# A change to a kernel

A Trainium2 kernel in raw Bass. Each change is traced through the code before it is run; then its result is given, and at the end why.

## The inputs

From the reference program:

~~~python
kernel_name = 'mk_flamingo_gated_d2_seqx_r4_b9a48d'
~~~

The reference program's inputs, by name, type and shape:

~~~text
x: float32 [16, 112, 256]
ctx_1024: float32 [16, 375, 256]
g_xattn: float32 [2]
g_ffn: float32 [2]
L0_xattn_Wq: float32 [16, 256, 16]
L0_xattn_bq: float32 [16, 16]
L0_xattn_Wk: float32 [16, 256, 16]
L0_xattn_bk: float32 [16, 16]
L0_xattn_Wv: float32 [16, 256, 16]
L0_xattn_bv: float32 [16, 16]
L0_xattn_Wo: float32 [256, 256]
L0_xattn_bo: float32 [256]
L0_ffn_router_w: float32 [256, 14]
L0_ffn_rms_w: float32 [14, 256]
L0_ffn_w1: float32 [14, 256, 512]
L0_ffn_w2: float32 [14, 512, 256]
L0_ffn_rms_w_s: float32 [2, 256]
L0_ffn_w1_s: float32 [2, 256, 512]
L0_ffn_w2_s: float32 [2, 512, 256]
L1_xattn_Wq: float32 [256, 256]
L1_xattn_bq: float32 [256]
L1_xattn_Wk: float32 [256, 256]
L1_xattn_bk: float32 [256]
L1_xattn_Wv: float32 [256, 256]
L1_xattn_bv: float32 [256]
L1_xattn_Wo: float32 [256, 256]
L1_xattn_bo: float32 [256]
L1_ffn_router_w: float32 [4, 256]
L1_ffn_rn_g: float32 [256]
L1_ffn_rn_b: float32 [256]
L1_ffn_w1: float32 [4, 256, 512]
L1_ffn_ln_g: float32 [4, 512]
L1_ffn_ln_b: float32 [4, 512]
L1_ffn_w2: float32 [4, 512, 256]
L1_ffn_on_g: float32 [256]
L1_ffn_on_b: float32 [256]
~~~

## The kernel

This version passes the check below. Parts that the changes do not touch are left out, as marked.

~~~python
from contextlib import ExitStack
import concourse.bass as bass
from concourse import mybir
ALU = mybir.AluOpType
ACT = mybir.ActivationFunctionType
AX = mybir.AxisListType.X
# ... lines 7 to 12 stand in the diff
KD = D // P
H, DH = 16, 16
N = B * T
GB = 4
# ... lines 17 to 20 left out
E0, E0S, E1 = 14, 2, 4
QW = 2 * T
# ... lines 23 to 28 stand in the diff
        return
    engine.wait_ge(sem, value)
# ... lines 31 to 37 left out
class Core:
    def __init__(self, nc, ctx):
# ... lines 40 to 46 stand in the diff
        self.g_x = self.sb("g_x", [P, 2], F32)
        self.g_f = self.sb("g_f", [P, 2], F32)
# ... lines 49 to 52 left out
        self.gate = self.sb("gate", [T, 2, B], F32)
        self.pos = self.sb("pos", [T, 2, B], mybir.dt.int32)
        self.rstd2 = self.sb("rstd2", [T, B], F32)
        self.ps = ctx.enter_context(nc.psum_tensor("ps", [P, 8, 512], F32))
    def sb(self, name, shape, dt, ctx=None):
        return (ctx or self.ctx).enter_context(self.nc.sbuf_tensor(name, shape, dt))
    def sem(self, name):
        self.sems.append(self.nc.alloc_semaphore(name=name))
        return self.sems[-1]
# ... lines 62 to 66 left out
def setup(nc, k, x, g_xattn, g_ffn):
    x_in, g_in, id_zero, id_done, tanh_done = (k.sem("setup_" + s) for s in
                                               ("x_in", "g_in", "id_zero", "id_done", "tanh"))
    with nc.Block() as block:
        @block.sync
        def _(sp):
            sp.dma_start(k.xs[:], x.rearrange("b t d -> t b d")).then_inc(x_in, 16)
# ... lines 74 to 77 left out
        def _(pool):
            nc.gpsimd.memset(k.ident[:], 0.0).then_inc(id_zero, 1)
            pool.wait_ge(id_zero, 1)
            nc.gpsimd.affine_select(out=k.ident[:], in_=k.ident[:], compare_op=ALU.not_equal, fill=1.0,
                                    base=0, pattern=[[-1, P]], channel_multiplier=1).then_inc(id_done, 1)
# ... lines 83 to 89 left out
def normalise(nc, k, name, rms=None, again=None):
    stats_done, var_done, root_done, rstd_done, xn_done, full, hi_done, lo_done, sq_done, sq_root, r_done, aux = (
        k.sem(f"{name}_{s}") for s in ("stats", "var", "root", "rstd", "xn", "full", "hi", "lo", "sq",
                                       "sqroot", "r", "aux"))
    with ExitStack() as ctx:
# ... lines 95 to 100 left out
        with nc.Block() as block:
            @block.vector
            def _(dve):
                nc.vector.memset(eps[:, 0:1], LN_EPS).then_inc(eps_set, 1)
                nc.vector.memset(eps[:, 1:2], RMS_EPS).then_inc(eps_set, 1)
                for b in range(B):
                    nc.vector.bn_stats(stats[:, b, :], k.xs[:, b, :]).then_inc(stats_done, 1)
# ... lines 108 to 138 left out
            def _(act):
# ... lines 140 to 142 left out
                if rms:
# ... lines 144 to 150 left out
                    nc.scalar.activation(rms[1][:], sums[:], ACT.Sqrt, bias=eps[:, 1:2],
                                         scale=1.0 / D).then_inc(sq_root, 1)
# ... lines 153 to 202 left out
        self.b, self.half, self.odd = b, half, odd
# ... lines 204 to 211 left out
def l0_attention(nc, k, ctxT, Wq, bq, Wk, bk, Wv, bv, Wo, bo, xd):
    with ExitStack() as ctx:
        sb = lambda name, shape, dt: k.sb("a0_" + name, shape, dt, ctx)
        sem = lambda name: k.sem("a0_" + name)
# ... lines 216 to 218 left out
        pair = sb("pair", [P, 2], F32)
# ... lines 220 to 227 left out
        with nc.Block() as block:
            @block.sync
            def _(sp):
# ... lines 231 to 233 left out
                for g in range(NG):
                    rows = slice(GB * g, GB * (g + 1))
                    sp.wait_ge(q_lo, (g + 1) * KD * 2)
                    for jj in range(JJ):
                        for a, part in ((0, 0), (1, 0), (2, 1)):
                            sp.dma_start(stkQ[32 * a:32 * a + 32, rows, :, jj, :],
                                         QS[32 * jj:32 * jj + 32, part, rows].rearrange("p b t h q -> p b t (h q)")).then_inc(q_in, 16)
                sp.wait_ge(q_in, NG * 3 * JJ * 16)
            @block.vector
            def _(dve):
                nc.vector.tensor_reduce(pair[:], k.ident[:].rearrange("p (h two d) -> p two h d", two=2, d=DH),
                                        mybir.AxisListType.XY, ALU.add).then_inc(pair_sum, 1)
                dve.wait_ge(pair_sum, 1)
                nc.vector.tensor_scalar(pair[:], pair[:], DH ** -0.5, None, ALU.mult).then_inc(pair_done, 1)
# ... lines 248 to 251 left out
                for g in range(NG):
                    rows = slice(GB * g, GB * (g + 1))
                    dve.wait_ge(q_copied, KD * (g + 1))
                    for t in range(KD):
                        q = qf[:, t, g * GT:(g + 1) * GT].rearrange("p (b q) -> p b q", q=T)
                        for h in range(2):
                            n = (g * KD + t) * 2 + h
                            nc.vector.tensor_scalar(QS[:, 0, rows, t, h, :], q, pair[:, h:h + 1], None, ALU.mult).then_inc(q_hi, 1)
                            dve.wait_ge(q_hi, n + 1)
                            nc.vector.scalar_tensor_tensor(QS[:, 1, rows, t, h, :], q, pair[:, h:h + 1],
                                                           QS[:, 0, rows, t, h, :], ALU.mult, ALU.subtract).then_inc(q_lo, 1)
# ... lines 263 to 295 left out
        mx = sb("mx", [T, 2, H], F32)
        cneg = sb("cneg", [HH, 2, 2, 2, T], BF16)
        oT = sb("oT", [P, T], F32)
# ... lines 299 to 304 stand in the diff
        psMX = k.ps[:, 4:6, :]
        psPV = k.ps[:, 6, 0:T]
# ... lines 307 to 310 left out
        one_set, ones_in, v_ones, passed, zero_set = sem("oneset"), sem("onesin"), sem("vones"), sem("passed"), sem("zeroset")
        ctx_in = [sem(f"ctxin{i}") for i in range(2)]
        k_sp, k_pool = ([sem(f"kin{q}{i}") for i in range(4)] for q in ("sp", "pool"))
# ... lines 314 to 335 left out
        with nc.Block() as block:
            @block.sync
            def _(sp):
# ... lines 339 to 347 stand in the diff
                    sp.sem_inc(passed, 1)
                    sp.dma_start(ctxF[:, l.odd], ctxT[bass.ds(l.b, 1)].rearrange("b (t p) s -> p (b t) s", p=P))\
                        .then_inc(ctx_in[l.odd], 16)
                def place_maxima(n, half):
                    sp.wait_ge(turn_free, 2 * n.b + half + 1)
                    for part in range(2):
                        sp.dma_start(stkQ[96 + part:97 + part, bass.ds(n.b, 1), half].rearrange("o b j (h q) -> o (b j h) q", q=T),
# ... lines 355 to 456 left out
            def _(act):
                act.wait_ge(v_ones, 1)
                def emit(p, b, n, w, x, l):
                    for s in range(NJ):
                        row, g = (p, 2 + s // 2) if s < 4 else (b, s // 2 - 2)
                        if row is not None and s % 2 == 0:
                            act.wait_ge(pv_full, row.b * NH + g + 1)
                            nc.scalar.activation(oT[:], psPV, ACT.Copy).then_inc(o_copied, 1)
                        if w is not None and s % 2 == 0:
# ... lines 466 to 473 left out
                            else:
# ... lines 475 to 477 left out
                                nc.scalar.activation(V[:, w.slot, c0:c0 + nc_, :, 0:DH],
                                                     psP[:C, 0:nc_ * D].rearrange("p (c h d) -> p c h d", c=nc_, d=DH),
                                                     ACT.Copy).then_inc(v_free, 1)
# ... lines 481 to 484 left out
                        if s == 1:
                            for row in x:
                                act.wait_ge(ctx_in[row.odd], row.half * 16 + 16)
                                at_least(act, proj_full, row.b * TASKS - 2 * TASKS + TASKS)
                                nc.scalar.activation(ctxH[:, row.odd], ctxF[:, row.odd], ACT.Copy).then_inc(ctx_hi, 1)
                run(act, emit)
# ... lines 491 to 496 stand in the diff
                def emit(p, b, n, w, x, l):
# ... lines 498 to 509 left out
            def _(dve):
# ... lines 511 to 523 left out
                def finish(b, g):
# ... lines 525 to 527 left out
                    nc.vector.tensor_tensor(
                        attn[:, bass.ds(b.b, 1), g * QH * DH:(g + 1) * QH * DH].rearrange("p o (h d) -> p (o h) d", d=DH),
                        psO[:, :, 0:DH], rden[:, g % 2, :].unsqueeze(2).broadcast_to([T, QH, DH]), ALU.mult).then_inc(o_free, 1)
                def emit(p, b, n, w, x, l):
                    for s in range(NJ):
# ... lines 533 to 541 left out
                        if w is not None and s in (1, 3):
                            i = s // 2
                            dve.wait_ge(k_hi, w.b * KD + i + 1)
                            nc.vector.scalar_tensor_tensor(KS[:, w.odd, 1, i, :], psP[:, :S], bias[:, 1, i:i + 1],
                                                           KS[:, w.odd, 0, i, :], ALU.add, ALU.subtract).then_inc(k_free, 1)
                run(dve, emit)
        output_projection(nc, k, "a0", attn, bias[:, 2, :], wo, bo_b, ctx)
def output_projection(nc, k, name, attn, bv, wo, bo_b, ctx):
    aT = [k.sb(f"{name}_aT_{p}", [P, 2, KD, GT], BF16, ctx) for p in ("hi", "lo")]
    t_full, hi_done, lo_done, y_full, y_used, sum_done = (
# ... lines 552 to 606 left out
    def link(ins):
        count[0] += 1
        ins.then_inc(sem, 1)
        engine.wait_ge(sem, count[0])
# ... lines 611 to 620 left out
def route(nc, k, name, router_dram, E, gate, eps, factor, ctx, rms=None, affine=None):
    EP = max(E, 8)
    sb = lambda n_, shape, dt: k.sb(f"{name}_r_{n_}", shape, dt, ctx)
    sem = lambda n_: k.sem(f"{name}_r_{n_}")
# ... lines 625 to 627 left out
    iota_i, iota = sb("iotai", [T, EP], mybir.dt.int32), sb("iota", [T, EP], F32)
# ... lines 629 to 634 left out
        sem(s) for s in ("in", "iota", "parts", "sumsfull", "full", "expready", "exp", "step"))
    over = lambda ap: ap.unsqueeze(2).broadcast_to([T, B, EP])
    logits = k.ps[:T, 0, 0:B * E].rearrange("p (b e) -> p b e", e=E)
    with nc.Block() as block:
# ... lines 639 to 661 left out
        def _(dve):
# ... lines 663 to 667 left out
            if affine:
                scale, offset, rstd = affine
# ... lines 670 to 705 left out
            link(tt(red[:], m8[:, :, 0], m8[:, :, 1], ALU.add))
            link(ts(red[:], red[:], eps, None, ALU.add))
            link(nc.vector.reciprocal(red[:], red[:]))
            link(ts(red[:], red[:], factor, None, ALU.mult))
            for i in range(2):
                link(tt(pick[:, i], iota[:].unsqueeze(1).broadcast_to([T, B, EP]), over(idxf[:, :, i]), ALU.is_equal))
                link(tt(pick[:, i], pick[:, i], over(m8[:, :, i]), ALU.mult))
            link(tt(pick[:, 0], pick[:, 0], pick[:, 1], ALU.add))
            link(tt(gate[:, :, 0:E], pick[:, 0, :, 0:E], over_e(red[:]), ALU.mult))
SLOT_S = E0
class Load:
    def __init__(self, n, shared, e, slot):
        self.n, self.shared, self.e, self.slot = n, shared, e, slot
        self.scale = E0 + e if shared else e
# ... lines 720 to 723 left out
class Unit0:
    def __init__(self, u):
        self.u, self.odd = u, u % 2
        self.shared = u // SH if u < 2 * SH else None
        self.block = u - 2 * SH if self.shared is None else None
        self.part = u % SH if self.shared is not None else None
# ... lines 730 to 736 stand in the diff
        E = E0
        w1 = [sb(f"w1{p}", [P, E0 + 1, KD, HID], BF16) for p in ("hi", "lo")]
# ... lines 739 to 743 left out
        xg = sb("xg", [P, 3, D], F32)
# ... lines 745 to 748 left out
        yo = sb("yo", [P, 3, D], F32)
# ... lines 750 to 754 left out
        iota_i = sb("iotai", [T, 2 * E + NBLK], mybir.dt.int32)
        iota = sb("iota", [T, 2 * E + NBLK], F32)
        tri = sb("tri", [T, T], F32)
        trib = sb("trib", [T, 2, T], BF16)
        L, EX, tmp = (xg[:T, i, 0:B * E].rearrange("p (b e) -> p b e", e=E) for i in range(3))
        pick = sb("pick", [T, 2, B, E], F32)
        Mb = sb("Mb", [T, B + 1, E], BF16)
        top, gate = sb("top", [T, 2, B], F32), k.gate
        red, red2 = sb("red", [T, B], F32), sb("red2", [T, B], F32)
        cnt, nblk, incl, base = (sb(n_, [T, E], F32) for n_ in ("cnt", "nblk", "incl", "base"))
        cmp = yo[:T].rearrange("p i d -> p (i d)")
        ones_e = sb("ones", [T, E], F32)
        posf, pos = sb("posf", [T, 2, B], F32), k.pos
        bexf, bexp = sb("bexf", [1, NBLK], F32), sb("bexp", [1, NBLK], mybir.dt.int32)
        LOADS = l0_loads()
        units = [Unit0(u) for u in range(UNITS)]
# ... lines 771 to 777 stand in the diff
            sem(s) for s in ("rwin", "rin", "made", "tri", "w1hi", "w1lo", "w2hi", "w2lo", "epsset", "stats", "var", "root",
                             "step", "xndve", "xnact", "xfull", "xhi", "xlo", "rp", "logits", "expready", "exp", "mb",
                             "rank", "pos", "bexp", "scattered", "tfull", "thi", "tlo", "upfull", "act", "hhi", "hlo",
# ... lines 781 to 783 left out
        iota_e, iota_c, iota_b = iota[:, 0:E], iota[:, E:2 * E], iota[:, 2 * E:]
        logits = k.ps[:T, 6, 0:B * E].rearrange("p (b e) -> p b e", e=E)
        rank = k.ps[:T, 7, 0:(B + 1) * E].rearrange("p (b e) -> p b e", e=E)
        over_e = lambda ap: ap.unsqueeze(2).broadcast_to([T, B, E])
        RANK_AT = 3
        SCATTER_FROM, SCATTERS = 9, 5
        XG_AHEAD = 3
# ... lines 791 to 798 left out
        with nc.Block() as block:
            @block.sync
            def _(sp):
# ... lines 802 to 811 left out
                        sp.wait_ge(w2_lo, l.n - NRAW + 1)
                    sp.dma_start(raw2[:, i], s2[l.e].rearrange("(t p) n -> p t n", p=P)).then_inc(w_in2[i], 16)
# ... lines 814 to 830 stand in the diff
                nc.gpsimd.iota(iota_i[:, E:2 * E], pattern=[[P, E]], base=0, channel_multiplier=0).then_inc(made, 1)
                nc.gpsimd.iota(iota_i[:, 2 * E:], pattern=[[1, NBLK]], base=0, channel_multiplier=0).then_inc(made, 1)
                nc.gpsimd.memset(tri[:], 1.0).then_inc(tri_done, 1)
                pool.wait_ge(tri_done, 1)
                nc.gpsimd.affine_select(out=tri[:], in_=tri[:], compare_op=ALU.is_gt, fill=0.0, base=0,
                                        pattern=[[1, T]], channel_multiplier=-1).then_inc(tri_done, 1)
                def split2(l):
                    i = l.n % NRAW
                    pool.wait_ge(w_in2[i], 16 * (l.n // NRAW + 1))
                    pool.wait_ge(w2_hi, l.n + 1)
# ... lines 841 to 860 stand in the diff
                    pe.wait_ge(xn_dve, (g + 1) * GB // 2)
# ... lines 862 to 865 left out
                    for i in range(GB):
                        for t in range(KD):
                            last = nc.tensor.transpose(k.ps[:, bank + t, i * T:(i + 1) * T],
                                                       k.xn[:, GB * g + i, t * P:(t + 1) * P], k.ident[:T, :T])
# ... lines 870 to 885 left out
                def turned(s):
                    b = s.block
                    pe.wait_ge(xg_in[b % 3], 16 * (b // 3 + 1))
                    at_least(pe, t_lo, b - 1)
                    for t in range(KD):
                        last = nc.tensor.transpose(k.ps[:, 6 + s.odd, t * P:(t + 1) * P], xg[:, b % 3, t * P:(t + 1) * P], k.ident[:])
                    last.then_inc(t_full, 1)
# ... lines 893 to 944 left out
            def _(act):
                act.wait_ge(var_done, B)
# ... lines 947 to 951 left out
                for b in range(0, B, 2):
                    nc.scalar.activation(k.xn[:, b, :], k.xs[:, b, :], ACT.Identity, bias=nmean[:, b:b + 1],
                                         scale=sc[:, b:b + 1]).then_inc(xn_act, 1)
                act.wait_ge(rw_in, 32)
                def split1(l):
# ... lines 957 to 960 left out
                    for t in range(KD):
                        nc.scalar.activation(w1[0][:, l.slot, t, :], raw1[:, i, t, :], ACT.Copy,
                                             scale=rw[:, l.scale, t:t + 1]).then_inc(w1_hi, 1)
                def high2(l):
                    i = l.n % NRAW
                    act.wait_ge(w_in2[i], 16 * (l.n // NRAW + 1))
                    nc.scalar.activation(w2[0][:, l.slot], raw2[:, i], ACT.Copy).then_inc(w2_hi, 1)
                split1(LOADS[0])
                high2(LOADS[0])
                for g in range(NG):
                    act.wait_ge(x_full, g + 1)
                    bank = 2 * (g % 2)
                    nc.scalar.activation(k.xT[0][:, :, cols(g)], k.ps[:, bank:bank + 2, :GT], ACT.Copy).then_inc(x_hi, 1)
# ... lines 974 to 978 left out
                def x_high(s):
                    act.wait_ge(t_full, s.block + 1)
                    at_least(act, up_full, s.u - 1)
                    nc.scalar.activation(xgT[0][:, s.odd], k.ps[:, 6 + s.odd, 0:KD * P].rearrange("p (t n) -> p t n", t=KD),
                                         ACT.Copy).then_inc(t_hi, 1)
                def silu(s):
# ... lines 985 to 988 left out
                    else:
                        nc.scalar.activation(hf[:].rearrange("p (o n) -> p o n", o=2), k.ps[:, 2 * s.odd:2 * s.odd + 2, 0:2 * QW],
# ... lines 991 to 999 stand in the diff
                        x_high(t)
# ... lines 1001 to 1012 left out
            def _(dve):
                link = linker(dve, step)
                tt, ts, stt = nc.vector.tensor_tensor, nc.vector.tensor_scalar, nc.vector.scalar_tensor_tensor
                nc.vector.memset(eps[:, 0:1], LN_EPS).then_inc(eps_set, 1)
                nc.vector.memset(eps[:, 1:2], RMS_EPS).then_inc(eps_set, 1)
                for b in range(B):
                    nc.vector.bn_stats(stats[:, b, :], k.xs[:, b, :]).then_inc(st_done, 1)
                for b in range(B):
                    dve.wait_ge(st_done, b + 1)
                    nc.vector.bn_aggr(k.mv[:, b, :], stats[:, b, :]).then_inc(var_done, 1)
                dve.wait_ge(made, 3)
                nc.vector.tensor_copy(iota[:], iota_i[:]).then_inc(made, 1)
# ... lines 1025 to 1032 left out
                dve.wait_ge(var_done, B)
# ... lines 1034 to 1039 left out
                stt(nmean[:], k.mv[:, :, 0], -1.0, sc[:], ALU.mult, ALU.mult).then_inc(norm_done, 1)
                for b in range(1, B, 2):
                    ts(k.xn[:, b, :], k.xs[:, b, :], k.mv[:, b, 0:1], sc[:, b:b + 1], ALU.subtract, ALU.mult).then_inc(xn_dve, 1)
# ... lines 1043 to 1057 left out
                def split2(l):
                    i = l.n % NRAW
                    dve.wait_ge(w_in2[i], 16 * (l.n // NRAW + 1))
                    dve.wait_ge(y_full, SH)
                    nc.vector.tensor_copy(w2[0][:, l.slot], raw2[:, i]).then_inc(last_hi, 1)
                    dve.wait_ge(last_hi, 1)
                    tt(w2[1][:, l.slot], raw2[:, i], w2[0][:, l.slot], ALU.subtract).then_inc(last_lo, 1)
                def choose():
# ... lines 1066 to 1070 left out
                    for i in range(2):
                        if i == 0:
                            link(ts(pick[:, 0], L, 0.0, None, ALU.is_equal))
                        else:
                            dve.wait_ge(exp_done, 1)
                            link(stt(L, pick[:, 0], -1e30, L, ALU.mult, ALU.add))
                            link(nc.vector.reduce_max(top[:, 1, :], L, AX))
                            link(tt(pick[:, 1], L, over_e(top[:, 1, :]), ALU.is_equal))
                        link(tt(tmp, pick[:, i], iota_e.unsqueeze(1).broadcast_to([T, B, E]), ALU.mult))
                        link(nc.vector.reduce_max(red[:], tmp, AX))
                        link(tt(pick[:, i], tmp, over_e(red[:]), ALU.is_equal))
                    tt(Mb[:, 0:B, :], pick[:, 0], pick[:, 1], ALU.add).then_inc(mb_done, 1)
                    link(tt(tmp, pick[:, 1], EX, ALU.mult))
                    link(nc.vector.reduce_sum(top[:, 1, :], tmp, AX))
                    link(nc.vector.reduce_sum(red[:], EX, AX))
                    link(stt(red[:], red[:], L0_GATE_EPS, top[:, 1, :], ALU.mult, ALU.add))
# ... lines 1087 to 1093 stand in the diff
                    grid = cmp[:, 0:E * E].rearrange("p (e j) -> p e j", j=E)
                    link(tt(grid, cnt[:].unsqueeze(2).broadcast_to([T, E, E]), iota_c.unsqueeze(1).broadcast_to([T, E, E]), ALU.is_gt))
                    link(nc.vector.reduce_sum(nblk[:], grid, AX))
                    link(nc.vector.tensor_tensor_scan(incl[:], ones_e[:], nblk[:], 0.0, ALU.mult, ALU.add))
                    link(tt(base[:], incl[:], nblk[:], ALU.subtract))
                    link(ts(base[:], base[:], float(P), None, ALU.mult))
                    link(tt(tmp, rank[:, 0:B, :], base[:].unsqueeze(1).broadcast_to([T, B, E]), ALU.add))
# ... lines 1101 to 1103 left out
                    nc.vector.tensor_copy(pos[:], posf[:]).then_inc(pos_done, 1)
                    of = cmp[0:1, 0:NBLK * E].rearrange("p (i e) -> p i e", e=E)
                    link(tt(of, iota_b[0:1].unsqueeze(2).broadcast_to([1, NBLK, E]),
                            incl[0:1].unsqueeze(1).broadcast_to([1, NBLK, E]), ALU.is_ge))
# ... lines 1108 to 1120 left out
                def add_shared(s):
                    dve.wait_ge(y_full, s.u + 1)
                    for q in range(2):
                        b = 2 * s.part + q
                        at_least(dve, ys_used, B * s.shared)
                        stt(k.xs[:, b, :], k.ps[:T, 4 + s.odd, q * D:(q + 1) * D], k.tg_f[:T, 0:1], k.xs[:, b, :],
                            ALU.mult, ALU.add).then_inc(ys_used, 1)
# ... lines 1128 to 1130 left out
                for s in range(-2, UNITS):
# ... lines 1132 to 1140 left out
                    if s == SH - 1:
                        split2(LOADS[-1])
# ... lines 1143 to 1147 left out
class Ready:
    def __init__(self, nc, k, ctx):
        sb = lambda name, shape, dt: k.sb("f1_" + name, shape, dt, ctx)
        self.w1 = [sb(f"w1{p}", [P, E1, KD, HID], BF16) for p in ("hi", "lo")]
        self.w2 = [sb(f"w2{p}", [P, E1, HM, D], BF16) for p in ("hi", "lo")]
        self.ln = sb("ln", [P, 2, E1, HM], F32)
# ... lines 1154 to 1160 stand in the diff
        NP = B // 2
        SCALE = D ** -0.5
# ... lines 1163 to 1170 left out
        W = [sb(f"W{p}", [P, KD, D + 1], BF16) for p in ("hi", "lo")]
        wcol = sb("wcol", [P, KD], F32)
# ... lines 1173 to 1179 stand in the diff
        mv3 = sb("mv3", [T, B, 2], F32)
        rstd3 = sb("rstd3", [T, B], F32)
# ... lines 1182 to 1201 left out
        r_in, vec_in, rt_done, rp_done, off_full, off_done, w_hi, w_lo, log_full, log_done, on_done = (
            sem(s) for s in ("rin", "vecin", "rtdone", "rpdone", "offfull", "offdone", "whi", "wlo", "logfull", "logdone", "ondone"))
# ... lines 1204 to 1223 stand in the diff
        batch = lambda b: 0 <= b < B
        pair = lambda p: 0 <= p < NP
        cols = lambda p: slice(2 * p * T, 2 * (p + 1) * T)
        two = lambda p: slice(2 * p, 2 * p + 2)
        in_pair = lambda b: slice((b % 2) * T, (b % 2 + 1) * T)
        ps_pair = lambda bank: k.ps[:, bank, 0:KD * 2 * T].rearrange("p (t q) -> p t q", t=KD)
        with nc.Block() as block:
            @block.sync
            def _(sp):
# ... lines 1233 to 1241 left out
                for b in range(B):
                    load(b)
                    if b == 2:
# ... lines 1245 to 1247 left out
                        for i, n in enumerate(("ln_g", "ln_b")):
                            sp.dma_start(f1.ln[:, i], a["F1_" + n]).then_inc(vec_in, 16)
                        for i, n in enumerate(("on_g", "on_b")):
                            sp.dma_start(f1.on[:, i, :], a["F1_" + n].partition_broadcast(T)).then_inc(vec_in, 16)
                    if 3 <= b < 3 + E1:
                        e = b - 3
                        sp.dma_start(raw1[:, e], a["F1_w1"][e].rearrange("(t p) n -> p t n", p=P)).then_inc(e_in[e], 16)
                        sp.dma_start(raw2[:, e], a["F1_w2"][e].rearrange("(t p) n -> p t n", p=P)).then_inc(e_in[e], 16)
# ... lines 1256 to 1273 stand in the diff
                        nc.gpsimd.tensor_tensor(k.rstd[:, two(p)], v2[:, two(p)], half[:], ALU.pow).then_inc(rstd_done, 1)
                    if i % 2 == 0 and pair((i - 2) // 2):
                        p = (i - 2) // 2
                        pool.wait_ge(v3_ready, p + 1)
                        nc.gpsimd.tensor_tensor(rstd3[:, two(p)], v3[:, two(p)], half[:], ALU.pow).then_inc(rstd3_done, 1)
                    b = i + 2
                    if batch(b):
# ... lines 1281 to 1283 left out
                        nc.gpsimd.tensor_tensor(k.xs[:, b, :], k.xs[:, b, :], cb[:], ALU.add).then_inc(cb_done, 1)
# ... lines 1285 to 1288 left out
                    if 0 <= n < 2 * E1:
                        pool.wait_ge(w_hi, n + 1)
                        if n % 2 == 0:
                            nc.gpsimd.tensor_tensor(f1.w1[1][:, n // 2], raw1[:, n // 2], f1.w1[0][:, n // 2], ALU.subtract).then_inc(w_lo, 1)
                        else:
                            nc.gpsimd.tensor_tensor(f1.w2[1][:, n // 2], raw2[:, n // 2], f1.w2[0][:, n // 2], ALU.subtract).then_inc(w_lo, 1)
                pool.wait_ge(w_lo, 2 * E1)
                pool.wait_ge(r2_ready, 1)
                nc.gpsimd.tensor_tensor(k.rstd2[:], v3[:], half[:, 0:1].broadcast_to([T, B]), ALU.pow).then_inc(r2_done, 1)
                pool.wait_ge(r2_done, 1)
            @block.tensor
            def _(pe):
# ... lines 1301 to 1326 left out
                def scores(b):
                    if b == 0:
                        pe.wait_ge(split_lo, 1)
                    pe.wait_ge(qk_lo, KD * (b // 2 + 1))
# ... lines 1331 to 1421 left out
            def _(act):
# ... lines 1423 to 1427 left out
                def normed(b, rstd, nm, ready, done):
                    act.wait_ge(ready, b // 2 + 1)
                    nc.scalar.activation(k.xn[:, b, :], k.xs[:, b, :], ACT.Identity, bias=nm[:, b:b + 1],
                                         scale=rstd[:, b:b + 1]).then_inc(done, 1)
# ... lines 1432 to 1449 left out
                for i in range(FIRST, LAST):
# ... lines 1451 to 1475 left out
                    if batch(i):
# ... lines 1477 to 1479 left out
                        nc.scalar.activation(pT[:, b % 2], k.ps[:C, PT, 0:SC * T].rearrange("p (c q) -> p c q", c=SC),
                                             ACT.Copy).then_inc(pt_copied, 1)
# ... lines 1482 to 1494 left out
                    if 0 <= n < 2 * E1:
                        act.wait_ge(e_in[n // 2], 32)
                        if n % 2 == 0:
                            nc.scalar.activation(f1.w1[0][:, n // 2], raw1[:, n // 2], ACT.Copy).then_inc(w_hi, 1)
                        else:
                            nc.scalar.activation(f1.w2[0][:, n // 2], raw2[:, n // 2], ACT.Copy).then_inc(w_hi, 1)
            @block.vector
            def _(dve):
                tt, ts, stt = nc.vector.tensor_tensor, nc.vector.tensor_scalar, nc.vector.scalar_tensor_tensor
                dve.wait_ge(b_in, 48)
                nc.vector.tensor_copy(wide[:, 0], bias[:, 0, :].unsqueeze(2).broadcast_to([P, KD, T])).then_inc(wide_set, 1)
                nc.vector.tensor_copy(wide[:, 1], bias[:, 2, :].unsqueeze(2).broadcast_to([P, KD, T])).then_inc(wide_set, 1)
                def weights():
# ... lines 1508 to 1512 left out
                    stt(A[1][:], k.ps[:, ST, :].rearrange("p (t n) -> p t n", t=KD), -SCALE, A[0][:],
                        ALU.mult, ALU.subtract).then_inc(split_lo, 1)
                    dve.wait_ge(split_hi, 2)
                    stt(V[1][:], k.ps[:, PT, :].rearrange("p (t n) -> p t n", t=KD), k.tg_x[:, 1:2], V[0][:],
# ... lines 1517 to 1522 left out
                    tt(cb[:], k.ps[:T, Y1, :D], bo_b[:], ALU.add).then_inc(wide_set, 1)
# ... lines 1524 to 1534 stand in the diff
                    if b % 2 == 1:
                        p = b // 2
                        dve.wait_ge(var_done, b + 1)
                        ts(v2[:, two(p)], k.mv[:, two(p), 1], LN_EPS, None, ALU.add).then_inc(v_ready, 1)
# ... lines 1539 to 1551 left out
                for i in range(FIRST, LAST):
                    if batch(i):
                        b = i
                        dve.wait_ge(s_full, b + 1)
                        nc.vector.tensor_reduce(low[:, b:b + 1], k.ps[:T, ST, :S], AX, ALU.min).then_inc(low_done, 1)
                        dve.wait_ge(low_done, b + 1)
                        dve.wait_ge(qbk_done, b + 1)
                        ts(shift[:, b:b + 1], low[:, b:b + 1], qbk[:, b:b + 1], qbk[:, b:b + 1], ALU.add, ALU.subtract).then_inc(shift_done, 1)
                    if batch(i - 1):
                        b = i - 1
                        dve.wait_ge(mt_hi, b + 1)
                        tt(mT[1][:, b % 2], k.ps[:, MT, 0:KD * T].rearrange("p (t q) -> p t q", t=KD), mT[0][:, b % 2],
                           ALU.subtract).then_inc(mt_lo, 1)
                    if i == 6:
                        dve.wait_ge(off_full, 1)
                        dve.wait_ge(log_full, 1)
                        nc.vector.tensor_copy(f1.offset[:], k.ps[:T, X3, 0:E1]).then_inc(off_done, 1)
                    if i % 2 == 1 and pair((i + 1) // 2):
                        p = (i + 1) // 2
                        for m in range(KD):
                            dve.wait_ge(qk_hi, KD * (p + 1))
                            stt(qkT[1][:, p % 2, m, :], k.ps[:, QK, m * 2 * T:(m + 1) * 2 * T], bqk[:, m:m + 1], qkT[0][:, p % 2, m, :],
                                ALU.add, ALU.subtract).then_inc(qk_lo, 1)
                    if i % 2 == 1 and pair((i + 3) // 2):
                        p = (i + 3) // 2
                        dve.wait_ge(rstd_done, p + 1)
                        stt(nm2[:, two(p)], k.mv[:, two(p), 0], -1.0, k.rstd[:, two(p)], ALU.mult, ALU.mult).then_inc(nm_done, 1)
                    if i % 2 == 1 and pair((i - 3) // 2):
                        p = (i - 3) // 2
                        dve.wait_ge(rstd3_done, p + 1)
                        stt(nm3[:, two(p)], mv3[:, two(p), 0], -1.0, rstd3[:, two(p)], ALU.mult, ALU.mult).then_inc(nm3_done, 1)
                    if batch(i + 1):
# ... lines 1584 to 1586 left out
                        stt(k.xs[:, b, :], k.ps[:T, Y2, :D], k.tg_x[:T, 1:2], k.xs[:, b, :], ALU.mult, ALU.add).then_inc(y2_used, 1)
# ... lines 1588 to 1623 left out
def l1_experts(nc, k, a, f1):
    with ExitStack() as ctx:
        sb = lambda name, shape, dt: k.sb("f1_" + name, shape, dt, ctx)
        sem = lambda name: k.sem("f1_" + name)
        gate = sb("gate", [T, B, E1], F32)
        w1, w2, ln, on = f1.w1, f1.w2, f1.ln, f1.on
        L, EX, tmp, first, second = (sb(n, [T, B, E1], F32) for n in ("L", "EX", "tmp", "first", "second"))
        order = sb("order", [T, E1], F32)
# ... lines 1632 to 1663 left out
        with nc.Block() as block:
# ... lines 1665 to 1687 left out
            def _(act):
                act.wait_ge(eps_set, 1)
                def emit(s, t, m):
# ... lines 1691 to 1700 left out
                    if s is not None:
                        act.wait_ge(shift_done, s.n + 1)
                        at_least(act, t_full, s.n - 1)
                        nc.scalar.activation(z[:, s.odd, :], k.ps[:T, s.odd, :], ACT.Identity, bias=shift[:, s.odd:s.odd + 1],
                                             scale=rstd[:, s.odd:s.odd + 1]).then_inc(z_done, 1)
# ... lines 1706 to 1718 left out
            def _(dve):
# ... lines 1720 to 1750 left out
                def choose():
                    link = linker(dve, step)
                    tt, ts, stt = nc.vector.tensor_tensor, nc.vector.tensor_scalar, nc.vector.scalar_tensor_tensor
# ... lines 1754 to 1779 left out
        a_done, v_done, sq_done, r_done, n_done, g_done, add_done, x_done, stored = (
            sem(s) for s in ("ostat", "ovar", "osq", "or", "on1", "on2", "on3", "ox", "stored"))
        with nc.Block() as block:
            @block.vector
            def _(dve):
# ... lines 1785 to 1795 left out
                for g in range(NG):
                    r = slice(GB * g, GB * (g + 1))
                    wide = lambda i: on[:, i, :].unsqueeze(1).broadcast_to([T, GB, D])
                    dve.wait_ge(n_done, GB * (g + 1))
                    nc.vector.tensor_tensor(acc[:, r, :], acc[:, r, :], wide(0), ALU.mult).then_inc(g_done, 1)
                    nc.vector.tensor_tensor(k.xs[:, r, :], k.xs[:, r, :], wide(1), ALU.add).then_inc(add_done, 1)
                    dve.wait_ge(g_done, g + 1)
                    dve.wait_ge(add_done, g + 1)
                    nc.vector.tensor_tensor(k.xs[:, r, :], k.xs[:, r, :], acc[:, r, :], ALU.add).then_inc(x_done, 1)
# ... lines 1805 to 1809 left out
            def _(sp):
                for g in range(NG):
                    sp.wait_ge(x_done, g + 1)
                    sp.dma_start(a["out"][GB * g:GB * (g + 1)].rearrange("b t d -> t b d"),
                                 k.xs[:, GB * g:GB * (g + 1), :]).then_inc(stored, 16)
                sp.wait_ge(stored, 16 * NG)
def store(nc, k, out):
    stored = k.sem("stored")
    with nc.Block() as block:
        @block.sync
        def _(sp):
            sp.dma_start(out.rearrange("b t d -> t b d"), k.xs[:]).then_inc(stored, 16)
            sp.wait_ge(stored, 16)
def build(nc, a, out, stages=4):
    a = dict(a, out=out)
    with ExitStack() as ctx:
# ... lines 1826 to 1842 stand in the diff
        else:
            store(nc, k, out)
# ... lines 1845 to 1882 left out
~~~

## The check

Each version is built for the chip and then run in the instruction-level simulator with its race detector on. The run must end, and the outputs must be finite and agree with the reference within bounds. A version can fail by a data race, a semaphore race, a deadlock, NaN or inf, wrong values, a read of memory that it has not written, or a refusal by the build. The simulator fills memory that was never written with NaN and refuses most reads of bytes that still belong to an earlier tile.

## Change 1, to the kernel above

~~~diff
--- before.py
+++ after.py
@@ -7,6 +7,7 @@
 F32 = mybir.dt.float32
 BF16 = mybir.dt.bfloat16
 U32 = mybir.dt.uint32
+I32 = mybir.dt.int32
 P = 128
 B, T, D = 16, 112, 256
 S, SC, C = 375, 3, 125
@@ -23,6 +24,7 @@
 LN_EPS = 1e-5
 RMS_EPS = 1.1920929e-07
 L0_GATE_EPS, L1_GATE_EPS = 1e-9, 1e-8
+ROW = D + 2
 NBLK = (2 * N - E0 - (2 * N - E0) % P) // P + E0
 def at_least(engine, sem, value):
     if isinstance(value, int) and value <= 0:
@@ -40,7 +42,8 @@
         self.nc, self.ctx = nc, ctx
         self.sems = []
         self.xs = self.sb("xs", [T, B, D], F32)
-        self.xn = self.sb("xn", [T, B, D], F32)
+        self.xn_row = self.sb("xn", [T, B, ROW], F32)
+        self.xn = self.xn_row[:, :, 0:D]
         self.xT = [self.sb(f"xT_{p}", [P, KD, N], BF16) for p in ("hi", "lo")]
         self.ident = self.sb("ident", [P, P], F32)
         self.filled = nc.alloc_semaphore(name="filled")
@@ -299,6 +302,7 @@
         rden = sb("rden", [T, 2, QH], F32)
         attn = k.xn
         zero = sb("zero", [P, D], F32)
+        spare = sb("spare", [P, NBLK, 2], F32)
         ONES = 200
         one = sb("one", [4 * KD * JJ * S // ONES, ONES], BF16)
         psST = k.ps[:, 0:4, :].rearrange("p (u b) (two n) -> p u (b two) n", u=2, two=2)
@@ -339,9 +343,10 @@
                 sp.wait_ge(one_set, 1)
                 for r in range(2):
                     sp.dma_start(stkK[96 + r:97 + r].rearrange("o a t j s -> o (a t j s)"), one[:]).then_inc(ones_in, 16)
-                sp.wait_ge(zero_set, 1)
-                sp.dma_start(xd.rearrange("(n p) d -> p n d", p=P),
-                             zero[:].unsqueeze(1).broadcast_to([P, NBLK, D])).then_inc(k.filled, 16)
+                sp.wait_ge(zero_set, 3)
+                rows = xd.rearrange("(n p) d -> p n d", p=P)
+                sp.dma_start(rows[:, :, 0:D], zero[:].unsqueeze(1).broadcast_to([P, NBLK, D])).then_inc(k.filled, 16)
+                sp.dma_start(rows[:, :, D:ROW], spare[:]).then_inc(k.filled, 16)
                 def load(l):
                     if not isinstance(l.b, int) or l.b >= 2:
                         sp.wait_ge(ctx_lo, l.b - 1)
@@ -491,6 +496,8 @@
             @block.gpsimd
             def _(pool):
                 nc.gpsimd.memset(zero[:], 0.0).then_inc(zero_set, 1)
+                nc.gpsimd.memset(spare[:, :, 1], 0.0).then_inc(zero_set, 1)
+                nc.gpsimd.iota(spare[:, :, 0].bitcast(I32), pattern=[[P, NBLK]], base=2 * N, channel_multiplier=1).then_inc(zero_set, 1)
                 nc.gpsimd.memset(V[:], 0.0).then_inc(v_zero, 1)
                 pool.wait_ge(v_zero, 1)
                 nc.gpsimd.memset(V[:, :, :, :, DH], 1.0).then_inc(v_ones, 1)
@@ -730,7 +737,7 @@
         self.width = P if self.shared is None else QW
 SH = B // 2
 UNITS = 2 * SH + NBLK
-def l0_experts(nc, k, a, xd, yd, filled):
+def l0_experts(nc, k, a, xd, ya, filled):
     with ExitStack() as ctx:
         sb = lambda name, shape, dt: k.sb("f0_" + name, shape, dt, ctx)
         sem = lambda name: k.sem("f0_" + name)
@@ -771,7 +778,9 @@
         w_in1 = [sem(f"win1{i}") for i in range(NRAW)]
         w_in2 = [sem(f"win2{i}") for i in range(NRAW)]
         xg_in = [sem(f"xgin{i}") for i in range(3)]
-        y_st = [sem(f"yst{i}") for i in range(3)]
+        ig = sb("ig", [P, NBLK, 2], F32)
+        ig_in, gate_set, rows_set = sem("igin"), sem("gateset"), sem("rowsset")
+        y_put = [sem(f"yput{i}") for i in range(3)]
         (rw_in, r_in, made, tri_done, w1_hi, w1_lo, w2_hi, w2_lo, eps_set, st_done, var_done, root_done, step, xn_dve,
          xn_act, x_full, x_hi, x_lo, rp_done, logits_done, exp_ready, exp_done, mb_done, rank_done, pos_done, bexp_done,
          scattered, t_full, t_hi, t_lo, up_full, act_done, h_hi, h_lo, y_full, y_out, ys_used, rms_done, ms_done, norm_done) = (
@@ -814,17 +823,12 @@
                 for l in LOADS:
                     load(l)
                 sp.wait_ge(scattered, 16 * 2 * B)
-                for b in range(NBLK + XG_AHEAD):
-                    if b < NBLK:
-                        if b >= 3:
-                            sp.wait_ge(t_full, b - 2)
-                        sp.dma_start(xg[:, b % 3, :], xd[b * P:(b + 1) * P, :]).then_inc(xg_in[b % 3], 16)
-                    d = b - XG_AHEAD
-                    if d >= 0:
-                        sp.wait_ge(y_out, d + 1)
-                        sp.dma_start(yd[d * P:(d + 1) * P, :], yo[:, d % 3, :]).then_inc(y_st[d % 3], 16)
-                for i in range(3):
-                    sp.wait_ge(y_st[i], 16 * len(range(i, NBLK, 3)))
+                for b in range(NBLK):
+                    if b >= 3:
+                        sp.wait_ge(t_full, b - 2)
+                    sp.dma_start(xg[:, b % 3, :], xd[b * P:(b + 1) * P, 0:D]).then_inc(xg_in[b % 3], 16)
+                    if b == 1:
+                        sp.dma_start(ig[:], xd.rearrange("(n p) d -> p n d", p=P)[:, :, D:ROW]).then_inc(ig_in, 16)
             @block.gpsimd
             def _(pool):
                 nc.gpsimd.iota(iota_i[:, 0:E], pattern=[[-1, E]], base=E, channel_multiplier=0).then_inc(made, 1)
@@ -841,20 +845,36 @@
                     nc.gpsimd.tensor_tensor(w2[1][:, l.slot], raw2[:, i], w2[0][:, l.slot], ALU.subtract).then_inc(w2_lo, 1)
                 for l in LOADS[:SCATTER_FROM]:
                     split2(l)
-                pool.wait_ge(filled, 16)
+                pool.wait_ge(filled, 32)
                 pool.wait_ge(pos_done, 1)
                 pool.wait_ge(xn_act, B // 2)
                 ahead = list(LOADS[SCATTER_FROM:-1])
                 for n in range(2 * B):
                     i, b = n // B, n % B
+                    if b == 0:
+                        if i == 0:
+                            pool.wait_ge(gate_set, 1)
+                        else:
+                            split2(ahead.pop(0))
+                            pool.wait_ge(scattered, 16 * B)
+                        nc.gpsimd.iota(k.xn_row[:, :, D].bitcast(I32), pattern=[[T, B]], base=i * N, channel_multiplier=1).then_inc(rows_set, 1)
+                        nc.gpsimd.tensor_copy(k.xn_row[:, :, D + 1], gate[:, i, :]).then_inc(rows_set, 1)
+                        pool.wait_ge(rows_set, 2 * i + 2)
                     nc.gpsimd.indirect_dma_start(
                         out=xd, out_offset=bass.IndirectOffsetOnAxis(pos[:, i, b:b + 1], 0),
-                        in_=k.xn[:, b, :], in_offset=None, bounds_check=NBLK * P - 1, oob_is_err=True).then_inc(scattered, 16)
+                        in_=k.xn_row[:, b, :], in_offset=None, bounds_check=NBLK * P - 1, oob_is_err=True).then_inc(scattered, 16)
                     if n % SCATTERS == SCATTERS - 1 and ahead:
                         split2(ahead.pop(0))
                 for l in ahead:
                     split2(l)
-                pool.wait_ge(scattered, 16 * 2 * B)
+                pool.wait_ge(ig_in, 16)
+                for b in range(NBLK):
+                    pool.wait_ge(y_out, b + 1)
+                    nc.gpsimd.indirect_dma_start(
+                        out=ya, out_offset=bass.IndirectOffsetOnAxis(ig[:, b, 0:1].bitcast(I32), 0), in_=yo[:, b % 3, :],
+                        in_offset=None, bounds_check=2 * N + NBLK * P - 1, oob_is_err=True).then_inc(y_put[b % 3], 16)
+                for i in range(3):
+                    pool.wait_ge(y_put[i], 16 * len(range(i, NBLK, 3)))
             @block.tensor
             def _(pe):
                 for g in range(NG):
@@ -991,9 +1011,12 @@
                                              ACT.Silu).then_inc(act_done, 1)
                 def out(s):
                     act.wait_ge(y_full, s.u + 1)
+                    if s.block == 0:
+                        act.wait_ge(ig_in, 16)
                     if s.block >= 3:
-                        act.wait_ge(y_st[s.block % 3], 16 * (s.block // 3))
-                    nc.scalar.activation(yo[:, s.block % 3, :], k.ps[:, 4 + s.odd, 0:D], ACT.Copy).then_inc(y_out, 1)
+                        act.wait_ge(y_put[s.block % 3], 16 * (s.block // 3))
+                    nc.scalar.activation(yo[:, s.block % 3, :], k.ps[:, 4 + s.odd, 0:D], ACT.Copy,
+                                         scale=ig[:, s.block, 1:2]).then_inc(y_out, 1)
                 for s in range(-2, UNITS):
                     t, m, d = block_of(s + 2), unit_of(s + 1), unit_of(s)
                     if t is not None:
@@ -1087,7 +1110,7 @@
                     link(ts(red[:], red[:], 1.0, None, ALU.add))
                     link(nc.vector.reciprocal(red[:], red[:]))
                     link(ts(gate[:, 0, :], red[:], k.tg_f[:T, 0:1], None, ALU.mult))
-                    link(tt(gate[:, 1, :], gate[:, 0, :], top[:, 1, :], ALU.mult))
+                    tt(gate[:, 1, :], gate[:, 0, :], top[:, 1, :], ALU.mult).then_inc(gate_set, 1)
                 def place():
                     dve.wait_ge(rank_done, 1)
                     link(nc.vector.tensor_copy(cnt[:], rank[:, B, :]))
@@ -1154,7 +1177,7 @@
         self.on = sb("on", [T, 2, D], F32)
         self.offset = sb("offset", [T, E1], F32)
         self.logits = sb("logits", [T, B, E1], F32)
-def l1_attention(nc, k, a, yd, f1):
+def l1_attention(nc, k, a, ya, f1):
     with ExitStack() as ctx:
         sb = lambda name, shape, dt: k.sb("a1_" + name, shape, dt, ctx)
         sem = lambda name: k.sem("a1_" + name)
@@ -1173,7 +1196,6 @@
         bqk = sb("bqk", [P, KD], F32)
         c0 = sb("c0", [T, 1], F32)
         half = sb("half", [T, 2], F32)
-        yg = sb("yg", [T, 2, B, D], F32)
         stats = sb("stats", [T, B, 6], F32)
         stats3 = sb("stats3", [T, B, 6], F32)
         v2, v3 = sb("v2", [T, B], F32), sb("v3", [T, B], F32)
@@ -1204,20 +1226,20 @@
         SPLIT_FROM, LOW_FROM = 4, 6
         w_in, b_in, bo_in = sem("win"), sem("bin"), sem("boin")
         wv_in = sem("wvin")
-        yg_in = [sem(f"ygin{b}") for b in range(B)]
+        y_in = [[sem(f"yin{i}{p}") for p in range(NP)] for i in range(2)]
         cT_in = [sem(f"ctin{i}") for i in range(CT)]
         cR_in = [sem(f"crin{i}") for i in range(CR)]
         (wide_set, prod_full, split_hi, split_lo, small_set, half_set,
          s_full, m_full, qk_full, y2_full, pt_full, y1_full, x_full, x3_full,
          exp_done, mt_hi, qk_hi, pt_copied, xn_done, xn3_done, xt_hi, xt3_hi, ctx_hi, qbk_done,
-         low_done, shift_done, mt_lo, y2_used, qk_lo, add_done, st_done, var_done, v_ready, nm_done, xt_lo, xt3_lo,
+         low_done, shift_done, mt_lo, y2_used, qk_lo, st_done, var_done, v_ready, nm_done, xt_lo, xt3_lo,
          rden_done, y1_used, st3_done, var3_done, v3_ready, nm3_done,
          rstd_done, cb_done, ctx_lo, rstd3_done, r2_ready, r2_step, r2_done) = (
             sem(s) for s in (
                 "wideset", "prodfull", "splithi", "splitlo", "smallset", "halfset",
                 "sfull", "mfull", "qkfull", "y2full", "ptfull", "y1full", "xfull", "x3full",
                 "expdone", "mthi", "qkhi", "ptcopied", "xndone", "xn3done", "xthi", "xt3hi", "ctxhi", "qbkdone",
-                "lowdone", "shiftdone", "mtlo", "y2used", "qklo", "adddone", "stdone", "vardone", "vready", "nmdone", "xtlo", "xt3lo",
+                "lowdone", "shiftdone", "mtlo", "y2used", "qklo", "stdone", "vardone", "vready", "nmdone", "xtlo", "xt3lo",
                 "rdendone", "y1used", "st3done", "var3done", "v3ready", "nm3done",
                 "rstddone", "cbdone", "ctxlo", "rstd3done", "r2ready", "r2step", "r2done"))
         FIRST, LAST = -6, B + 6
@@ -1256,18 +1278,22 @@
                 sp.wait_ge(vec_in, 64)
             @block.gpsimd
             def _(pool):
-                def gather(b):
-                    for i in range(2):
-                        nc.gpsimd.indirect_dma_start(
-                            out=yg[:, i, b, :], out_offset=None, in_=yd,
-                            in_offset=bass.IndirectOffsetOnAxis(k.pos[:, i, b:b + 1], 0),
-                            bounds_check=NBLK * P - 1, oob_is_err=True).then_inc(yg_in[b], 16)
-                gather(0)
+                def rows(p, i):
+                    if i == 1:
+                        pool.wait_ge(y_in[0][p], 16)
+                    pool.dma_start(k.xs[:, two(p)], ya[i * N + 2 * p * T:i * N + 2 * (p + 1) * T].rearrange("(b t) d -> t b d", t=T),
+                                   accum_op=ALU.add).then_inc(y_in[i][p], 16)
+                for p in range(3):
+                    rows(p, 0)
+                for p in range(3):
+                    rows(p, 1)
                 nc.gpsimd.memset(half[:], -0.5).then_inc(half_set, 1)
                 pool.wait_ge(half_set, 1)
                 for i in range(FIRST, LAST):
-                    if batch(i + 7):
-                        gather(i + 7)
+                    if i % 2 == 0 and pair((i + 10) // 2) and i >= -4:
+                        rows((i + 10) // 2, 0)
+                    if i % 2 == 1 and pair((i + 9) // 2) and i >= -3:
+                        rows((i + 9) // 2, 1)
                     if i % 2 == 0 and pair((i + 4) // 2):
                         p = (i + 4) // 2
                         pool.wait_ge(v_ready, p + 1)
@@ -1524,11 +1550,7 @@
                     dve.wait_ge(wide_set, 3)
                     ts(cb[:], cb[:], k.tg_x[:T, 1:2], None, ALU.mult).then_inc(small_set, 1)
                 def front(b):
-                    dve.wait_ge(yg_in[b], 32)
-                    stt(k.xs[:, b, :], yg[:, 0, b, :], k.gate[:, 0, b:b + 1], k.xs[:, b, :], ALU.mult, ALU.add).then_inc(add_done, 1)
-                    dve.wait_ge(add_done, 2 * b + 1)
-                    stt(k.xs[:, b, :], yg[:, 1, b, :], k.gate[:, 1, b:b + 1], k.xs[:, b, :], ALU.mult, ALU.add).then_inc(add_done, 1)
-                    dve.wait_ge(add_done, 2 * b + 2)
+                    dve.wait_ge(y_in[1][b // 2], 16)
                     nc.vector.bn_stats(stats[:, b, :], k.xs[:, b, :]).then_inc(st_done, 1)
                     dve.wait_ge(st_done, b + 1)
                     nc.vector.bn_aggr(k.mv[:, b, :], stats[:, b, :]).then_inc(var_done, 1)
@@ -1826,17 +1848,17 @@
         k = Core(nc, ctx)
         setup(nc, k, a["x"], a["g_xattn"], a["g_ffn"])
         normalise(nc, k, "n0")
-        xd = nc.dram_tensor("f0_xd", (NBLK * P, D), F32, kind="Internal").ap()
-        yd = nc.dram_tensor("f0_yd", (NBLK * P, D), F32, kind="Internal").ap()
+        xd = nc.dram_tensor("f0_xd", (NBLK * P, ROW), F32, kind="Internal").ap()
+        ya = nc.dram_tensor("f0_ya", (2 * N + NBLK * P, D), F32, kind="Internal").ap()
         l0_attention(nc, k, a["ctxT"], a["L0_Wq"], a["L0_bq"], a["L0_Wk"], a["L0_bk"], a["L0_Wv"], a["L0_bv"],
                      a["L0_Wo"], a["L0_bo"], xd)
         k.release()
         if stages >= 2:
-            l0_experts(nc, k, a, xd, yd, k.filled)
+            l0_experts(nc, k, a, xd, ya, k.filled)
             k.release()
         if stages >= 3:
             f1 = Ready(nc, k, ctx)
-            l1_attention(nc, k, a, yd, f1)
+            l1_attention(nc, k, a, ya, f1)
             k.release()
         if stages >= 4:
             l1_experts(nc, k, a, f1)
~~~

### Trace

1. Hunks in order.
   - Constants: `I32`; `ROW = D + 2` = 258. `xn` becomes a 256-column view of `xn_row` [T,16,258], 128 more bytes per partition.
   - l0_attention: `spare` [P, NBLK, 2]; `zero_set` goes from 1 to 3; two fill DMAs on `k.filled`; a memset and an iota on Pool.
   - l0_experts: `ig`, `ig_in`, `gate_set`, `rows_set`, and `y_put` in place of `y_st`. SP no longer stores `yo`. Pool writes two extra columns, scatters 258-wide rows, then scatters `yo` into `ya`. ACT scales by `ig`. The last gate op increments `gate_set`.
   - l1_attention: `yg`, `yg_in` and `add_done` go. Accumulating DMAs add `ya` into `k.xs` on `y_in[i][p]`, and `front` waits on those.
   - build: `xd` is 258 wide; `ya` has 2N + NBLK*P rows.

2. Numbers. N = 1792 and 2N = 3584. (3584 - 14) % 128 = 114, so NBLK = 27 + 14 = 41. `spare` and `ig` are 41*2*4 = 328 bytes each. `yg`, 32768 bytes, disappears from l1. Growth elsewhere is 456 bytes in each of two stages. The full space total cannot be formed from the printed lines.

3. `k.xn` as a view. Is each printed use legal? The transposes read `k.xn[:, GB * g + i, t * P:(t + 1) * P]`, one row slice with unit step. ACT and DVE write `k.xn[:, b, :]`. `attn[:, bass.ds(b.b, 1), ...].rearrange("p o (h d) -> p (o h) d")` merges an `o` of size 1, so the row step of 258 does not enter. Partitions still come from dim 0. Uses in the omitted lines of `normalise` and `output_projection` are not printed.

4. Fill. Pool issues memset `zero`, memset `spare[:, :, 1]` and iota `spare[:, :, 0]`, each +1; `sp.wait_ge(zero_set, 3)` needs all three, so both sources are fully written. The iota gives 2N + 128n + p, and `rows` puts [p, n] at xd row 128n + p, so padding row r carries index 3584 + r. Its maximum is 3584 + 5247 = 8831, equal to the bound `2*N + NBLK*P - 1`. The two DMAs touch disjoint columns, and `pool.wait_ge(filled, 32)` needs all of both. The 8-byte runs make 5248 descriptors per side, about 328 per engine, far under the 65,535 the Trainium skill's DMA page gives as the limit.

5. Lifetime of `spare`. Could l0_experts overwrite it while the fill still reads? `k.filled` is first waited on, in printed lines, by Pool in l0_experts. The fill is issued before the context loads, and the whole attention block follows. What `k.release()` and the block end wait for is left out, as are the addresses. This stays a small open risk.

6. First scatter half, n = 0. Pool waits `filled` 32, `pos_done`, `xn_act` 8, then `gate_set` 1. Is `gate[:, 0, :]` complete then? It is written by a `link`, which makes DVE wait before it issues `gate[:, 1, :]`, so `gate_set` covers both. The lost `link` on the last gate op leaves the linker's own count consistent, since `count` rises only inside `link`. The next printed DVE op, in `place`, writes `cnt`, which that gate op does not read.

7. Iota then writes column 256 with i*1792 + 112*b + t, through an int32 view of 4-byte elements, and `tensor_copy` writes the gate to column 257. Both operands are SBUF, and Pool needs no PSUM. `pool.wait_ge(rows_set, 2)` orders both before the DMA. Only columns 256 and 257 are touched, so the PE transposes of 0:256 do not overlap. The index bits travel in an fp32 tensor as small finite patterns under a same-type copy.

8. Second half, n = 16. Does the iota overwrite columns the first 16 DMAs still read? `pool.wait_ge(scattered, 16 * B)` waits for 256, and exactly 16 DMAs have been issued, so no later DMA can fill the count. `rows_set` then has to reach 4. Closed.

9. `ahead.pop(0)` at n = 16. With 14 routed and 2 shared experts there are 16 loads, so `LOADS[9:-1]` has six entries. Pops now fall at n = 4, 9, 14, 16, 19, 24; before, at 4 to 29 by fives. The unguarded pop finds three left. Is a cycle made by waiting on `w2_hi` earlier? All six splits already stood before the last scatters n = 30 and 31, and SP issues every load before it waits on `scattered`. The new position adds no requirement that was not already ahead of `scattered` reaching 512.

10. `xg` loads. SP waits 16*32 = 512 on `scattered`, so both halves are in. `L`, `EX` and `tmp` alias `xg`; Pool waited for `gate_set` and `pos_done` before scattering, so the DVE uses in `choose` and those leading to `pos` are over. At b = 3 SP waits `t_full` 1, the transpose of block 0; at b = 40, `t_full` 38. `ig` is issued at b = 1, before any `t_full` wait, so ACT's `ig_in` wait at block 0 cannot close a cycle.

11. `yo` and `y_put`. For block 3, ACT waits `y_put[0]` at 16, Pool's scatter of block 0. Pool for block 3 waits `y_out` 4. At block 40 (slot 1) ACT waits 16*13 = 208, and blocks 1 to 37 on that slot are 13 DMAs. No DMA on that semaphore is issued past the one awaited. The final waits are 224, 224 and 208 for 14, 14 and 13 blocks. `scale=ig[:, s.block, 1:2]` is a [P,1] fp32 operand, which the Trainium skill's ScalarE page allows; Pool waits `ig_in` too before using the offsets.

12. Contents of `ya`. Each token and choice carries its own row i*N + 112*b + t, so rows 0 to 3583 are each written once, and padding rows go to distinct rows above. This avoids the repeated-index hazard. The gate already holds `k.tg_f`, as the removed DVE adds used it, so the value is the same sum.

13. Accumulating DMAs. The source `ya[i*N + 224p : +224]` as "t b d" is [112, 2, 256], matching `k.xs[:, two(p)]`. The Trainium skill's DMA page requires accumulation on GpSimd and a wait between accumulates to the same bytes: `pool.wait_ge(y_in[0][p], 16)` precedes the i = 1 DMA, and each semaphore carries one DMA. Different pairs touch different rows.

14. Coverage. Pairs 0 to 2 go first. At i = -4, `rows(3, 0)`; at -3, `rows(3, 1)`; at 4 and 5, pair 7. All eight pairs get both halves, in order.

15. Deadlock in l1? Pool at i = -2 waits for `v_ready` 2, needing pair 1, issued before the loop. At i = 2 it needs pair 3, finished at -3; at i = 10, pair 7, issued at 5. Pool is always ahead of what it needs. The exact DVE call site of `front` is left out, but if it lies just before Pool's `rstd` use, its pair was issued at least about three iterations earlier.

16. `front` waits `y_in[1][b // 2]` 16 before `bn_stats`. Later readers and writers of those rows go through DVE's `v_ready` and `nm_done`, hence after the accumulate. The wait at Pool's `cb` add is in lines left out. `add_done` has no remaining printed use in l1_attention.

17. Weighing. No printed line leads to a fault. The riskiest access is the read-modify-write of `k.xs` by two accumulating DMAs, closed by `pool.wait_ge(y_in[0][p], 16)` and by `front`'s wait. The rewrite of the index column is closed by the 256 wait. What remains open is the lifetime of `spare`, the space total and unseen uses of `k.xn`. The forecast is that the version passes.

Verdict before the run: it passes the check (chance of passing: 77 in 100).

### Result

The version passed the check. It also gave the right result on a Trainium2 chip.

## Why change 1 passed

A near version failed with a data race:

~~~text
RaceCondition: Single-core race (core 0)
WRITE(f0_ya) without proper synchronization with prior op WRITE(f0_ya) that updates f0_yput1 to 16, but this WRITE only waited on f0_yput1 >= 0 since its last clear or decrement (4 increments before that are not counted). Both are SDMA packets (numbered per (queue, engine) ring, over the whole run, in the order their producers registered them): prior is packet #129 on SWDGE queue 0 (qPoolDynamic) engine 7; current is packet #131 on SWDGE queue 0 (qPoolDynamic) engine 7: same ring (engine 7), but no packet from #129 up to (not including) #131 carries DMB or WB, and a bit on the later packet its [cut]
[cut]
~~~

From that version to this one (the hunks that bear on the fault; one other is left out):

~~~diff
--- before.py
+++ after.py
@@ -302,5 +302,6 @@
         rden = sb("rden", [T, 2, QH], F32)
         attn = k.xn
-        zero = sb("zero", [P, ROW], F32)
+        zero = sb("zero", [P, D], F32)
+        spare = sb("spare", [P, NBLK, 2], F32)
         ONES = 200
         one = sb("one", [4 * KD * JJ * S // ONES, ONES], BF16)
@@ -343,7 +344,8 @@
                 for r in range(2):
                     sp.dma_start(stkK[96 + r:97 + r].rearrange("o a t j s -> o (a t j s)"), one[:]).then_inc(ones_in, 16)
-                sp.wait_ge(zero_set, 2)
-                sp.dma_start(xd.rearrange("(n p) d -> p n d", p=P),
-                             zero[:].unsqueeze(1).broadcast_to([P, NBLK, ROW])).then_inc(k.filled, 16)
+                sp.wait_ge(zero_set, 3)
+                rows = xd.rearrange("(n p) d -> p n d", p=P)
+                sp.dma_start(rows[:, :, 0:D], zero[:].unsqueeze(1).broadcast_to([P, NBLK, D])).then_inc(k.filled, 16)
+                sp.dma_start(rows[:, :, D:ROW], spare[:]).then_inc(k.filled, 16)
                 def load(l):
                     if not isinstance(l.b, int) or l.b >= 2:
@@ -495,6 +497,6 @@
             def _(pool):
                 nc.gpsimd.memset(zero[:], 0.0).then_inc(zero_set, 1)
-                pool.wait_ge(zero_set, 1)
-                nc.gpsimd.iota(zero[:, D:D + 1].bitcast(I32), pattern=[[0, 1]], base=2 * N, channel_multiplier=1).then_inc(zero_set, 1)
+                nc.gpsimd.memset(spare[:, :, 1], 0.0).then_inc(zero_set, 1)
+                nc.gpsimd.iota(spare[:, :, 0].bitcast(I32), pattern=[[P, NBLK]], base=2 * N, channel_multiplier=1).then_inc(zero_set, 1)
                 nc.gpsimd.memset(V[:], 0.0).then_inc(v_zero, 1)
                 pool.wait_ge(v_zero, 1)
@@ -871,5 +873,5 @@
                     nc.gpsimd.indirect_dma_start(
                         out=ya, out_offset=bass.IndirectOffsetOnAxis(ig[:, b, 0:1].bitcast(I32), 0), in_=yo[:, b % 3, :],
-                        in_offset=None, bounds_check=2 * N + P - 1, oob_is_err=True).then_inc(y_put[b % 3], 16)
+                        in_offset=None, bounds_check=2 * N + NBLK * P - 1, oob_is_err=True).then_inc(y_put[b % 3], 16)
                 for i in range(3):
                     pool.wait_ge(y_put[i], 16 * len(range(i, NBLK, 3)))
@@ -1848,5 +1850,5 @@
         normalise(nc, k, "n0")
         xd = nc.dram_tensor("f0_xd", (NBLK * P, ROW), F32, kind="Internal").ap()
-        ya = nc.dram_tensor("f0_ya", (2 * N + P, D), F32, kind="Internal").ap()
+        ya = nc.dram_tensor("f0_ya", (2 * N + NBLK * P, D), F32, kind="Internal").ap()
         l0_attention(nc, k, a["ctxT"], a["L0_Wq"], a["L0_bq"], a["L0_Wk"], a["L0_bk"], a["L0_Wv"], a["L0_bv"],
                      a["L0_Wo"], a["L0_bo"], xd)
~~~

The fragile place is the scatter of `yo` into `ya`. Pool issues one indirect DMA per block and waits on `y_put` only after the loop. ACT waits `y_put[s.block % 3]` before it refills a `yo` slot, so block b+3 follows block b's scatter, but neighbouring blocks may be in flight together. Their rows must therefore differ.

Token rows do differ: the index is i*N + 112*b + t. The padding rows are kept apart by `pattern=[[P, NBLK]], base=2 * N, channel_multiplier=1`, which gives xd row r the index 3584 + r, up to 8831. `ya` has 8832 rows and the bound is 8831.

The near version filled one column with `pattern=[[0, 1]]` and broadcast it over NBLK, so padding at partition p of every block pointed at row 3584 + p. The message reports that clash: WRITE(f0_ya) against WRITE(f0_ya) of `f0_yput1`, with a wait of only >= 0, both on one SWDGE ring. The prior write is block 1's scatter, the first to bring `y_put[1]` to 16. The later block is not printed, but it comes before block 4, whose `y_out` follows ACT's wait for `y_put[1]` at 16. The Trainium skill's DMA page gives the deciding rule: two DMAs through one engine and queue are not ordered, only the completion semaphore orders them. The later stage reads only `ya` rows below 2N, so the clash itself looks harmless there; no chip run of the near version is shown.

The trace in hindsight. The forecast was right. Steps 4 and 12 decided it: padding indices 3584 to 8831 and "distinct rows above". Step 12 names only the repeated-index hazard; the near run shows the same distinctness is needed between different scatters with no wait between them. Step 15 says pair 3 is "finished at -3"; its second DMA is only issued there, and completion is what `front` waits for. Step 17 calls the accumulate on `k.xs` "The riskiest access"; the near run broke at the `ya` scatter.

Step 5 left the lifetime of `spare` open, step 2 the space total, and steps 3 and 16 unseen uses; the pass settles these for the checked run. Step 9's 16 loads rest on the unprinted `l0_loads`, and step 15's "about three iterations" on the unprinted call of `front`.

To carry over. When scatters with no wait between them replace stores to disjoint rows, check that every index differs across all DMAs in flight, the padding rows included, and size the destination and bound for them.
